# A change to a kernel

A Trainium2 kernel in raw Bass. Each change is traced through the code before it is run; then its result is given, and at the end why.

## The inputs

From the reference program:

~~~python
kernel_name = 'mk_vit_tower_cls_d1_tok_img1024_r4_7347ae'
~~~

The reference program's inputs, by name, type and shape:

~~~text
x: float32 [16, 3, 112, 112]
cls_tok: float32 [1, 1, 256]
L0_tok_W: float32 [256, 768]
L0_attn_Wq: float32 [256, 256]
L0_attn_bq: float32 [256]
L0_attn_Wk: float32 [256, 256]
L0_attn_bk: float32 [256]
L0_attn_Wv: float32 [256, 256]
L0_attn_bv: float32 [256]
L0_attn_Wo: float32 [256, 256]
L0_attn_bo: float32 [256]
L0_ffn_gate_w: float32 [16, 256]
L0_ffn_w_gate: float32 [16, 256, 128]
L0_ffn_w_up: float32 [16, 256, 128]
L0_ffn_w_down: float32 [16, 128, 256]
L0_ffn_ws_gate: float32 [256, 128]
L0_ffn_ws_up: float32 [256, 128]
L0_ffn_ws_down: float32 [128, 256]
~~~

## The kernel

This version passes the check below. Parts that the changes do not touch are left out, as marked.

~~~python
from contextlib import ExitStack
import concourse.bass as bass
from concourse import mybir
F32 = mybir.dt.float32
BF16 = mybir.dt.bfloat16
ALU = mybir.AluOpType
ACT = mybir.ActivationFunctionType
AX = mybir.AxisListType
P = 128
BATCH = 16
SEQ = 50
DIM = 256
KD = DIM // P
HEADS = 16
HD = DIM // HEADS
TILES = BATCH // 2
TT = 2 * SEQ
SECOND = 64
ROWS = SECOND + SEQ
TOKENS = BATCH * SEQ
PATCH_IN = 768
KP = PATCH_IN // P
EXPERTS = 16
NEXP = EXPERTS + 1
FF = 128
WEXP = KD * 2 * FF + DIM
PAIRS = HEADS // 2
GROUPS = P // (2 * HD)
VCOL = 2 * HD + 2
HALF_TILES = TILES // 2
HALF = HALF_TILES * TT
EPS = 1e-5
SLOTS = 2 * TOKENS
BLOCKS = (SLOTS - EXPERTS) // P + EXPERTS
ROW = DIM + 1
UNROLL = 4
STORE = 4
FULL = TOKENS // P + 1
SWAP = [(i // HD) * HD + (i + HD // 2) % HD for i in range(32)]
def vit_block(nc, x_patches, w_patch, cls_rows, w_q, w_k, w_v, w_o, biases, bo_row,
              w_experts, w_route, c_rope, c_ident, c_mask, c_spread, c_kmask, c_vmask, c_ones,
              c_iota, c_power, c_before, c_limits, c_targets, sorted_x, expert_out, out):
    with ExitStack() as ctx:
        def sb(name, shape, dt=F32):
            return ctx.enter_context(nc.sbuf_tensor(name, shape, dt))
        def sem(name):
            return ctx.enter_context(nc.semaphore(name))
        bank = [ctx.enter_context(nc.psum_tensor(f"bank{i}", [P, 512], F32)) for i in range(4)]
        score_ps = ctx.enter_context(nc.psum_tensor("score_ps", [P, GROUPS, 512], F32))
# ... lines 50 to 55 left out
        wo = sb("wo", [P, KD, DIM])
        bias = sb("bias", [P, 6])
        bo = sb("bo", [TT, DIM])
        wexp = sb("wexp", [P, NEXP * WEXP])
        wroute = sb("wroute", [P, KD, EXPERTS])
# ... lines 61 to 71 left out
        hb = sb("hb", [TT, TILES, DIM])
# ... lines 73 to 76 left out
        hln = sb("hln", [TT, 2, DIM])
        hlnT = sb("hlnT", [P, KD, TILES, TT])
        hlnD = sb("hlnD", [P, KD, BATCH, 2, SEQ])
        qb = sb("qb", [P, 2, HALF])
        qc = sb("qc", [P, 2, HALF])
        qs = sb("qs", [P, 2, HALF])
        qr = sb("qr", [P, 2, HALF])
        kf = sb("kf", [P, 2, HALF])
        qT = sb("qT", [P, KD, TILES, TT])
        kM = sb("kM", [P, KD, 2, TILES, TT])
        vbd = sb("vbd", [TT, BATCH, PAIRS, VCOL])
        spare = xp[0:ROWS, :, :].rearrange("p t d -> p (t d)")
# ... lines 89 to 92 left out
        rinv = sb("rinv", [ROWS, HEADS])
        attn = sb("attn", [ROWS, 2, DIM])
        attnT = sb("attnT", [P, KD, TILES, TT])
        keys_space = kM[:, :, :, :, :].rearrange("p c i t s -> p (c i t s)")
        hrows = keys_space[0:TT, 0:TILES * ROW].rearrange("p (t d) -> p t d", t=TILES)
        xr = keys_space[:, TILES * ROW:(TILES + UNROLL) * ROW].rearrange("p (t d) -> p t d", t=UNROLL)
        hrows2 = spare[0:TT, 0:TILES * ROW].rearrange("p (t d) -> p t d", t=TILES)
        query_space = qT[:, :, :, :].rearrange("p c t s -> p (c t s)")
        yr = query_space[:, 0:UNROLL * DIM].rearrange("p (t d) -> p t d", t=UNROLL)
        xT = query_space[:, UNROLL * DIM:(UNROLL + 2) * DIM].rearrange("p (n d) -> p n d", n=2)
        gathered = vbd[:, :, :, :].rearrange("p b n v -> p (b n v)")[:, 0:2 * TILES * DIM].rearrange(
            "p (t i d) -> p t i d", t=TILES, i=2)
        values_space = hlnD[:, :, :, :, :].rearrange("p c b i s -> p (c b i s)")
        sg_shared = values_space[:, 0:TOKENS].rearrange("p (n s) -> p n s", n=2)
        act_shared = values_space[:, TOKENS:2 * TOKENS].rearrange("p (n s) -> p n s", n=2)
        sg = sb("sg", [P, 2, FF])
        act_rows = sb("act_rows", [P, 2, FF])
        actT = sb("actT", [P, 2, P])
# ... lines 111 to 113 left out
        before = sb("before", [TT, P])
# ... lines 115 to 124 left out
        ge = sb("ge", [TT, TILES, EXPERTS])
# ... lines 126 to 141 left out
        hb_ready = sem("hb_ready")
# ... lines 143 to 145 left out
        hln_ready = sem("hln_ready")
        lnT_done = sem("lnT_done")
        hlnT_ready = sem("hlnT_ready")
        hlnD_ready = sem("hlnD_ready")
# ... lines 150 to 153 left out
        kM_ready = sem("kM_ready")
        v_done = sem("v_done")
# ... lines 156 to 161 left out
        ptev_act = sem("ptev_act")
        ptev_dve = sem("ptev_dve")
        o_done = sem("o_done")
        o_ready = sem("o_ready")
        ot_done = sem("ot_done")
        attnT_ready = sem("attnT_ready")
        wo_done = sem("wo_done")
        h2_ready = sem("h2_ready")
        gate_done = sem("gate_done")
        gexp_ready = sem("gexp_ready")
# ... lines 172 to 180 left out
        silu_shared = sem("silu_shared")
# ... lines 182 to 191 left out
        hrows2_ready = sem("hrows2_ready")
# ... lines 193 to 203 left out
        def in_blocks(engine, step, head=None):
# ... lines 205 to 217 left out
        def runs(known, stage):
            return known is None or stage <= known < BLOCKS + stage
        def later_than(known, stage, back):
            return known is None or known - stage >= back
        lnT_ps = [bank[2], bank[3]]
        def tile_scores():
            return score_ps[0:ROWS, :, 0:4 * SEQ].rearrange("p g (s k) -> p g s k", k=SEQ)
        @block.sync
        def _(sp):
# ... lines 227 to 256 left out
            def step(i, m, n, known):
                if runs(known, 0):
                    if later_than(known, 0, UNROLL):
                        sp.wait_ge(xT_done, m - UNROLL + 1)
                        sp.wait_ge(target_ready, m - UNROLL + 1)
                    sp.dma_start(xr[:, n, :], sorted_x[bass.ds(m * P, P), :]).then_inc(xr_in[n], 16)
# ... lines 263 to 273 left out
        def _(pool):
# ... lines 275 to 278 left out
            for n in range(TILES):
                pool.wait_ge(ve_ready, n + 1)
                nc.gpsimd.tensor_tensor(rstd[:, n:n + 1], ve[:, n:n + 1], power[:, :], ALU.pow).then_inc(rstd_ready, 1)
            pool.wait_ge(small_in, 16 * 9)
            pool.wait_ge(h_ready, TILES)
            for t in range(TILES):
                nc.gpsimd.tensor_tensor(hb[:, t, :], h[:, t, :], bo[:, :], ALU.add).then_inc(hb_ready, 1)
            for j in range(8):
                pool.wait_ge(qb_ready, j + 1)
                cos = rope[:, 0:1, :].to_broadcast([P, HALF // SEQ, SEQ])
                nc.gpsimd.tensor_tensor(qc[:, j % 2, :].rearrange("p (b s) -> p b s", s=SEQ),
                                        qb[:, j % 2, :].rearrange("p (b s) -> p b s", s=SEQ),
                                        cos, ALU.mult).then_inc(qc_ready, 1)
            pool.wait_ge(table_in, 48)
            pool.wait_ge(o_done, TILES)
            for i, rows in enumerate((hrows, hrows2)):
                nc.gpsimd.tensor_copy(rows[:, :, DIM:ROW], targets[:, i, :].rearrange("p (t o) -> p t o", o=1)).then_inc(rows_marked, 1)
            for n in range(TILES, 2 * TILES):
                pool.wait_ge(ve_ready, n + 1)
                nc.gpsimd.tensor_tensor(rstd[:, n:n + 1], ve[:, n:n + 1], power[:, :], ALU.pow).then_inc(rstd_ready, 1)
            pool.wait_ge(rows_marked, 2)
            pool.wait_ge(sorted_zeroed, 16)
            pool.wait_ge(slots_ready, 1)
            pool.wait_ge(hln_ready, 2 * TILES)
            for i, rows in enumerate((hrows, hrows2)):
                if i:
                    pool.wait_ge(hrows2_ready, TILES)
                for t in range(TILES):
                    nc.gpsimd.indirect_dma_start(
                        out=sorted_x, out_offset=bass.IndirectOffsetOnAxis(slot_i[:, i, t:t + 1], 0),
                        in_=rows[:, t, :], in_offset=None).then_inc(scattered, 16)
            def step(i, m, n, known):
                if runs(known, 4):
                    j = m - 4
                    pool.wait_ge(target_ready, j + 1)
                    pool.wait_ge(y_ready, j + 1)
                    nc.gpsimd.indirect_dma_start(
                        out=expert_out, out_offset=bass.IndirectOffsetOnAxis(target_i[:, n:n + 1], 0),
                        in_=yr[:, n, :], in_offset=None, bounds_check=SLOTS - 1, oob_is_err=False).then_inc(y_out[n], 16)
                if runs(known, 1):
                    s = (n - 1) % UNROLL
                    loads = i + 1 if n >= 1 else i
                    pool.wait_ge(xr_in[s], 16 * loads)
                    if later_than(known, 1, UNROLL):
                        pool.wait_ge(y_out[s], 16 * (loads - 1))
                    nc.gpsimd.tensor_copy(target_i[:, s:s + 1], xr[:, s, DIM:ROW]).then_inc(target_ready, 1)
# ... lines 325 to 327 left out
        def _(act):
# ... lines 329 to 335 left out
            def mask_keys(j):
                half, c = j // 4, (j % 4) // 2
                act.wait_ge(rope_done, j + 1)
                for i in range(2):
                    dst = kM[:, c, i, half * HALF_TILES:(half + 1) * HALF_TILES, :].rearrange("p t s -> p (t s)")
                    nc.scalar.activation(dst, kf[:, (j // 2) % 2, :], ACT.Copy,
                                         scale=kmask[:, i:i + 1]).then_inc(kM_ready, 1)
            for j in range(8):
                act.wait_ge(proj_done, j + 1)
                if j >= 2:
                    act.wait_ge(rope_done, j - 1)
                nc.scalar.activation(qb[:, j % 2, :], bank[j % 2][:, 0:HALF], ACT.Identity,
                                     bias=bias[:, (j % 4):(j % 4) + 1]).then_inc(qb_ready, 1)
# ... lines 349 to 351 left out
            def exponentials(t):
                act.wait_ge(shift_done, t + 1)
                if t >= 2:
                    act.wait_ge(pt_done, 2 * (t - 1))
                nc.scalar.activation(probs[:, t % 2, :], shifted[:, t % 2, :], ACT.Exp).then_inc(exp_done, 1)
            exponentials(0)
            for t in range(TILES + 2):
                if t + 1 < TILES:
                    exponentials(t + 1)
                if t < TILES:
                    act.wait_ge(pt_done, 2 * t + 1)
                    if t >= 2:
                        act.wait_ge(o_done, t - 1)
                    nc.scalar.copy(probsT[:, t % 2, 0:GROUPS, :],
                                   bank[0][0:TT, 0:GROUPS * ROWS].rearrange("p (n q) -> p n q", n=GROUPS)).then_inc(ptev_act, 1)
                if t >= 2:
                    u = t - 2
                    act.wait_ge(ot_done, u + 1)
                    for c in range(KD):
                        src = bank[3][:, c * ROWS:c * ROWS + ROWS]
                        for b in range(2):
                            nc.scalar.activation(attnT[:, c, u, b * SEQ:(b + 1) * SEQ],
                                                 src[:, b * SECOND:b * SECOND + SEQ], ACT.Identity,
                                                 bias=bias[:, 4 + c:5 + c]).then_inc(attnT_ready, 1)
            for t in range(TILES):
                act.wait_ge(lnT_done, TILES + t + 1)
                nc.scalar.copy(hlnT[:, :, t, :],
                               lnT_ps[t % 2][:, 0:KD * TT].rearrange("p (c s) -> p c s", c=KD)).then_inc(hlnT_ready, 1)
            for t in range(TILES):
                act.wait_ge(hln_ready, TILES + t + 1)
                nc.scalar.copy(hrows2[:, t, 0:DIM], hrows[:, t, 0:DIM]).then_inc(hrows2_ready, 1)
            act.wait_ge(gate_done, TILES)
            nc.scalar.activation(ge[:, :, :].rearrange("p t e -> p (t e)"), score_ps[0:TT, 0, 0:TILES * EXPERTS],
                                 ACT.Exp, scale=-1.0).then_inc(gexp_ready, 1)
            for half in range(2):
                act.wait_ge(gu_shared, half + 1)
                nc.scalar.activation(sg_shared[:, half, :], bank[2 * half][:, 0:HALF], ACT.Silu).then_inc(silu_shared, 1)
            def step(i, m, n, known):
                if runs(known, 1):
                    j = m - 1
                    act.wait_ge(gu_done, j + 1)
                    if later_than(known, 1, 2):
                        act.wait_ge(act_ready, j - 1)
                    nc.scalar.activation(sg[:, (n - 1) % 2, :], bank[2 + (n - 1) % 2][:, 0:FF],
                                         ACT.Silu).then_inc(silu_ready, 1)
                if runs(known, 2):
                    j = m - 2
                    act.wait_ge(actT_done, j + 1)
                    if later_than(known, 2, 2):
                        act.wait_ge(y_done, j - 1)
                    nc.scalar.copy(actT[:, n % 2, :], score_ps[:, n % 2, 0:P]).then_inc(actT_ready, 1)
            in_blocks(act, step)
        @block.vector
        def _(dve):
            steps = [0]
            def in_order(instruction):
                steps[0] += 1
                instruction.then_inc(dve_step, 1)
                dve.wait_ge(dve_step, steps[0])
            def statistics(n, rows):
                in_order(nc.vector.bn_stats(stats[:, :], rows))
                in_order(nc.vector.bn_aggr(mv[:, n, :], stats[:, :]))
                nc.vector.tensor_scalar_add(ve[:, n:n + 1], mv[:, n, 1:2], EPS).then_inc(ve_ready, 1)
            def normalise(n, t):
                dve.wait_ge(rstd_ready, n + 1)
                if 2 <= n < TILES:
                    dve.wait_ge(lnT_done, n - 1)
                rows = hln[:, t % 2, :] if n < TILES else hrows[:, t, :]
                if n >= TILES:
                    rows = rows[:, 0:DIM]
                nc.vector.tensor_scalar(rows, h[:, t, :], mv[:, n, 0:1], rstd[:, n:n + 1],
                                        ALU.subtract, ALU.mult).then_inc(hln_ready, 1)
# ... lines 424 to 451 left out
            for b in range(BATCH):
                dve.wait_ge(v_done, b + 1)
                nc.vector.tensor_tensor(vbd[:, b, :, 0:2 * HD],
                                        bank[2 + b % 2][0:TT, 0:DIM].rearrange("p (n d) -> p n d", n=PAIRS),
                                        vmask[:, :].rearrange("p (n d) -> p n d", n=PAIRS), ALU.mult).then_inc(v_ready, 1)
            def shift(t):
                dve.wait_ge(s_done, t + 1)
                in_order(nc.vector.tensor_reduce(mx[:, :].rearrange("p (g s) -> p g s", g=GROUPS), tile_scores(),
                                                 AX.X, ALU.max))
                if t >= 2:
                    dve.wait_ge(exp_done, t - 1)
                nc.vector.tensor_tensor(
                    shifted[:, t % 2, :].rearrange("p (g s k) -> p g s k", g=GROUPS, k=SEQ), tile_scores(),
                    mx[:, :].rearrange("p (g s o) -> p g s o", g=GROUPS, o=1).to_broadcast([ROWS, GROUPS, 4, SEQ]),
                    ALU.subtract).then_inc(shift_done, 1)
            shift(0)
            for t in range(TILES + 1):
                if t + 1 < TILES:
                    shift(t + 1)
                if t < TILES:
                    dve.wait_ge(pt_done, 2 * t + 2)
                    if t >= 2:
                        dve.wait_ge(o_done, t - 1)
                    nc.vector.tensor_copy(probsT[:, t % 2, GROUPS:PAIRS, :],
                                          bank[1][0:TT, 0:GROUPS * ROWS].rearrange("p (n q) -> p n q", n=GROUPS)).then_inc(ptev_dve, 1)
                if t >= 1:
                    u = t - 1
                    dve.wait_ge(o_done, u + 1)
                    outs = bank[2][0:ROWS, 0:PAIRS * VCOL].rearrange("p (n v) -> p n v", v=VCOL)
                    in_order(nc.vector.reciprocal(rinv[:, :].rearrange("p (n i) -> p n i", i=2), outs[:, :, 2 * HD:VCOL]))
                    if u >= 2:
                        dve.wait_ge(ot_done, u - 1)
                    nc.vector.tensor_tensor(
                        attn[:, u % 2, :].rearrange("p (n i d) -> p n i d", i=2, d=HD),
                        outs[:, :, 0:2 * HD].rearrange("p n (i d) -> p n i d", i=2),
                        rinv[:, :].rearrange("p (n i o) -> p n i o", i=2, o=1).to_broadcast([ROWS, PAIRS, 2, HD]),
                        ALU.mult).then_inc(o_ready, 1)
            dve.wait_ge(hb_ready, TILES)
            for t in range(TILES + 1):
                if t < TILES:
                    dve.wait_ge(wo_done, t + 1)
                    nc.vector.tensor_tensor(h[:, t, :], bank[t % 2][0:TT, 0:DIM], hb[:, t, :], ALU.add).then_inc(h2_ready, 1)
                    dve.wait_ge(h2_ready, t + 1)
                    statistics(TILES + t, h[:, t, :])
                if t >= 1:
                    normalise(TILES + t - 1, t - 1)
            dve.wait_ge(gexp_ready, 1)
            in_order(nc.vector.tensor_scalar_add(ge[:, :, :], ge[:, :, :], 1.0))
            in_order(nc.vector.reciprocal(gs[:, :, :], ge[:, :, :]))
            wide = [TT, TILES, EXPERTS]
            def column(i):
                return top[:, i, :].rearrange("p (t o) -> p t o", o=1).to_broadcast(wide)
            iotas = iota[:, :].rearrange("p (o e) -> p o e", o=1).to_broadcast(wide)
            def choose(i, onehot):
                in_order(nc.vector.tensor_reduce(top[:, i, :], gs[:, :, :], AX.X, ALU.max))
                in_order(nc.vector.tensor_tensor(rtmp[:, :, :], gs[:, :, :], column(i), ALU.is_equal))
                in_order(nc.vector.tensor_tensor(rtmp[:, :, :], rtmp[:, :, :], iotas, ALU.mult))
                in_order(nc.vector.tensor_reduce(top[:, i + 2, :], rtmp[:, :, :], AX.X, ALU.min))
                in_order(nc.vector.tensor_tensor(onehot[:, :, :], iotas, column(i + 2), ALU.is_equal))
            choose(0, one1)
            in_order(nc.vector.scalar_tensor_tensor(gs[:, :, :], one1[:, :, :], -4.0, gs[:, :, :], ALU.mult, ALU.add))
            choose(1, one2)
            nc.vector.tensor_tensor(chosen[:, :, :], one1[:, :, :], one2[:, :, :], ALU.add).then_inc(chosen_ready, 1)
            in_order(nc.vector.tensor_tensor(top[:, 4, :], top[:, 0, :], top[:, 1, :], ALU.add))
            in_order(nc.vector.tensor_scalar_add(top[:, 4, :], top[:, 4, :], 1e-20))
# ... lines 517 to 519 left out
                in_order(nc.vector.tensor_scalar_mul(top[:, 6 + i, :], top[:, 6 + i, :], 2.5))
            def shared_product(half):
                dve.wait_ge(silu_shared, half + 1)
                nc.vector.tensor_tensor(act_shared[:, half, :], sg_shared[:, half, :], bank[2 * half + 1][:, 0:HALF],
                                        ALU.mult).then_inc(act_shared_ready, 1)
            shared_product(0)
            dve.wait_ge(ranks_done, 1)
# ... lines 527 to 554 left out
            def step(i, m, n, known):
                if runs(known, 0):
                    dve.wait_ge(xT_done, m + 1)
                    if later_than(known, 0, 2):
                        dve.wait_ge(gu_done, m - 1)
                    nc.vector.tensor_copy(xT[:, n % 2, :], bank[n % 2][:, 0:DIM]).then_inc(xT_ready, 1)
                if runs(known, 1):
                    j = m - 1
                    dve.wait_ge(silu_ready, j + 1)
                    if later_than(known, 1, 2):
                        dve.wait_ge(actT_done, j - 1)
                    nc.vector.tensor_tensor(act_rows[:, (n - 1) % 2, :], sg[:, (n - 1) % 2, :],
                                            bank[2 + (n - 1) % 2][:, FF:2 * FF], ALU.mult).then_inc(act_ready, 1)
                if runs(known, 3):
                    j = m - 3
                    s = (n - 3) % UNROLL
                    dve.wait_ge(y_done, j + 1)
                    uses = i if n >= 3 else i - 1
                    if later_than(known, 3, UNROLL):
                        dve.wait_ge(y_out[s], 16 * uses)
                    nc.vector.tensor_copy(yr[:, s, :], score_ps[:, 2 + (n - 3) % 2, 0:DIM]).then_inc(y_ready, 1)
            in_blocks(dve, step)
            for t in range(TILES):
                dve.wait_ge(gathered_in[t], 16)
                for i in range(2):
                    if i:
                        dve.wait_ge(acc_ready, 2 * t + 1)
                    nc.vector.scalar_tensor_tensor(h[:, t, :], gathered[:, t, i, :], top[:, 6 + i, t:t + 1], h[:, t, :],
                                                   ALU.mult, ALU.add).then_inc(acc_ready, 1)
        @block.tensor
        def _(pe):
            def transposes(n):
                t = n % TILES
                pe.wait_ge(hln_ready, n + 1)
                if n >= TILES + 2:
                    pe.wait_ge(hlnT_ready, n - TILES - 1)
                elif 2 <= n < TILES:
                    pe.wait_ge(hlnD_ready, KD * (n - 1))
                rows = hln[:, t % 2, :] if n < TILES else hrows[:, t, :]
                for c in range(KD):
                    last = nc.tensor.transpose(lnT_ps[t % 2][:, c * TT:(c + 1) * TT], rows[:, c * P:(c + 1) * P],
                                               ident[0:TT, 0:TT])
                last.then_inc(lnT_done, 1)
            pe.wait_ge(wp_in, 16)
            pe.wait_ge(ident_in, 16)
            for t in range(TILES + 2):
                if t < TILES:
# ... lines 602 to 604 left out
                    for k in range(KP):
                        last = nc.tensor.matmul(bank[t % 2][0:TT, 0:DIM], xp[:, t, k * TT:(k + 1) * TT], wp[:, k, :],
                                                start=(k == 0), stop=(k == KP - 1))
                    last.then_inc(tok_done, 1)
                if t >= 2:
                    transposes(t - 2)
# ... lines 611 to 633 left out
            def scores(t):
                if t >= 1:
                    pe.wait_ge(shift_done, t)
                for g in range(GROUPS):
                    nc.tensor.matmul(score_ps[0:ROWS, g, 0:4 * SEQ], spread[:, :], mask[:, :],
                                     start=True, stop=False, skip_group_check=True)
                for c in range(KD):
                    for b in range(2):
                        for g in range(GROUPS):
                            rows = slice(2 * HD * g, 2 * HD * (g + 1))
                            last = nc.tensor.matmul(
                                score_ps[b * SECOND:b * SECOND + SEQ, g, c * 2 * SEQ:(c + 1) * 2 * SEQ],
                                qT[rows, c, t, b * SEQ:(b + 1) * SEQ], kM[rows, c, :, t, b * SEQ:(b + 1) * SEQ],
                                start=False, stop=True, skip_group_check=True)
                last.then_inc(s_done, 1)
            def transposed_probs(t):
                pe.wait_ge(exp_done, t + 1)
                for c in range(KD):
                    if t >= 1:
                        pe.wait_ge((ptev_act, ptev_dve)[c], t)
                    for g in range(GROUPS):
                        col = (g * KD + c) * 2 * SEQ
                        last = nc.tensor.transpose(bank[c][0:TT, g * ROWS:(g + 1) * ROWS],
                                                   probs[:, t % 2, col:col + 2 * SEQ], ident[0:ROWS, 0:ROWS])
                    last.then_inc(pt_done, 1)
            def weighted_values(t):
                pe.wait_ge(ptev_act, t + 1)
                pe.wait_ge(ptev_dve, t + 1)
                if t >= 1:
                    pe.wait_ge(o_ready, t)
                for b in range(2):
                    width = SECOND if b == 0 else SEQ
                    for n in range(PAIRS):
                        last = nc.tensor.matmul(bank[2][b * SECOND:b * SECOND + width, n * VCOL:(n + 1) * VCOL],
                                                probsT[:, t % 2, n, b * SECOND:b * SECOND + width],
                                                vbd[:, 2 * t + b, n, :], start=True, stop=True)
                last.then_inc(o_done, 1)
            def transposed_outputs(t):
                pe.wait_ge(o_ready, t + 1)
                if t >= 1:
                    pe.wait_ge(attnT_ready, 4 * t)
                for c in range(KD):
                    last = nc.tensor.transpose(bank[3][:, c * ROWS:(c + 1) * ROWS], attn[:, t % 2, c * P:(c + 1) * P],
                                               ident[0:ROWS, 0:ROWS])
                last.then_inc(ot_done, 1)
            scores(0)
            pe.wait_ge(v_ready, BATCH)
            pe.wait_ge(ones_in, 16)
            for t in range(TILES + 2):
                if t + 1 < TILES:
                    scores(t + 1)
                if t < TILES:
                    transposed_probs(t)
                if 1 <= t <= TILES:
                    weighted_values(t - 1)
                if t >= 2:
                    transposed_outputs(t - 2)
            def gate(t):
                pe.wait_ge(hlnT_ready, t + 1)
                for k in range(KD):
                    last = nc.tensor.matmul(score_ps[0:TT, 0, t * EXPERTS:(t + 1) * EXPERTS], hlnT[:, k, t, :],
                                            wroute[:, k, :], start=(k == 0), stop=(k == KD - 1))
                last.then_inc(gate_done, 1)
            pe.wait_ge(attnT_ready, 4 * TILES)
            for t in range(TILES + 3):
                if t < TILES:
                    if t >= 2:
                        pe.wait_ge(h2_ready, t - 1)
                    for k in range(KD):
                        last = nc.tensor.matmul(bank[t % 2][0:TT, 0:DIM], attnT[:, k, t, :], wo[:, k, :],
                                                start=(k == 0), stop=(k == KD - 1))
                    last.then_inc(wo_done, 1)
                if 2 <= t < TILES + 2:
                    transposes(TILES + t - 2)
                if t >= 3:
                    gate(t - 3)
            pe.wait_ge(wexp_in, 16)
            pe.wait_ge(h2_ready, TILES)
            pe.wait_ge(hlnT_ready, TILES)
            shared = EXPERTS * WEXP
            for half in range(2):
                for v in range(2):
                    for k in range(KD):
                        at = shared + (2 * k + v) * FF
                        last = nc.tensor.matmul(bank[2 * half + v][:, 0:HALF], wexp[:, at:at + FF],
                                                hlnT[:, k, half * HALF_TILES:(half + 1) * HALF_TILES, :],
                                                start=(k == 0), stop=(k == KD - 1))
                last.then_inc(gu_shared, 1)
            pe.wait_ge(chosen_ready, 1)
            pe.wait_ge(table_in, 48)
# ... lines 724 to 726 left out
            for t in range(TILES):
                n = TILES - t
                last = nc.tensor.matmul(ranks_ps[:, t + 1:TILES + 1, :], ones[:, :],
                                        chosen[:, t:t + 1, :].to_broadcast([TT, n, EXPERTS]),
                                        start=False, stop=(t == TILES - 1), skip_group_check=True)
            last.then_inc(ranks_done, 1)
            for t in range(TILES):
                pe.wait_ge(act_shared_ready, t // HALF_TILES + 1)
# ... lines 735 to 743 left out
            def load_owners(i, known):
                first, count = (0, UNROLL - 1) if known == 0 else (i * UNROLL - 3, UNROLL + 2)
                if known == BLOCKS:
                    count = 3
                _, values = nc.values_load_multi_w_load_instructions(
                    owner_i[0:1, bass.ds(first, count)], engines=[mybir.EngineType.PE],
                    min_val=0, max_val=(EXPERTS - 1) * WEXP)
                for n in range(UNROLL):
                    for back in (1, 3):
                        at = n - back + (0 if known == 0 else 3)
                        owners[n, back] = values[at] if 0 <= at < count else None
            def step(i, m, n, known):
                if runs(known, 0):
                    pe.wait_ge(xr_in[n], 16 * (i + 1))
                    if later_than(known, 0, 2):
                        pe.wait_ge(xT_ready, m - 1)
                    for k in range(KD):
                        last = nc.tensor.transpose(bank[n % 2][:, k * P:(k + 1) * P], xr[:, n, k * P:(k + 1) * P],
                                                   ident[:, :])
                    last.then_inc(xT_done, 1)
                if runs(known, 1):
                    j = m - 1
                    at = owners[n, 1]
                    pe.wait_ge(xT_ready, j + 1)
                    if later_than(known, 1, 2):
                        pe.wait_ge(act_ready, j - 1)
                    for k in range(KD):
                        last = nc.tensor.matmul(bank[2 + (n - 1) % 2][:, 0:2 * FF], xT[:, (n - 1) % 2, k * P:(k + 1) * P],
                                                wexp[:, bass.ds(at + k * 2 * FF, 2 * FF)],
                                                start=(k == 0), stop=(k == KD - 1))
                    last.then_inc(gu_done, 1)
                if runs(known, 2):
                    j = m - 2
                    pe.wait_ge(act_ready, j + 1)
                    if later_than(known, 2, 2):
                        pe.wait_ge(actT_ready, j - 1)
                    nc.tensor.transpose(score_ps[:, n % 2, 0:P], act_rows[:, n % 2, :], ident[:, :]).then_inc(actT_done, 1)
                if runs(known, 3):
                    j = m - 3
                    at = owners[n, 3]
                    pe.wait_ge(actT_ready, j + 1)
                    if later_than(known, 3, 2):
                        pe.wait_ge(y_ready, j - 1)
                    nc.tensor.matmul(score_ps[:, 2 + (n - 3) % 2, 0:DIM], actT[:, (n - 3) % 2, :],
                                     wexp[:, bass.ds(at + KD * 2 * FF, DIM)],
                                     start=True, stop=True).then_inc(y_done, 1)
            in_blocks(pe, step, load_owners)
def laid_out(inputs):
    import numpy as np
    def f(name):
        return np.asarray(inputs[name])
# ... lines 795 to 797 left out
    rows = np.zeros((BATCH, SEQ, PATCH_IN), np.float32)
# ... lines 799 to 803 left out
    def projection(name):
        return f(name).T.reshape(KD, P, DIM).transpose(1, 0, 2)
    bq, bk, bv = (f(f"L0_attn_b{n}").reshape(KD, P) for n in "qkv")
    biases = np.stack([bq[0], bk[0], bq[1], bk[1], bv[0], bv[1]], axis=1)
    gate = np.concatenate([f("L0_ffn_w_gate"), f("L0_ffn_ws_gate")[None]]).reshape(NEXP, KD, P, FF)
    up = np.concatenate([f("L0_ffn_w_up"), f("L0_ffn_ws_up")[None]]).reshape(NEXP, KD, P, FF)
    down = np.concatenate([f("L0_ffn_w_down"), f("L0_ffn_ws_down")[None]])
    both = np.concatenate([gate, up], axis=3).transpose(2, 0, 1, 3).reshape(P, NEXP, KD * 2 * FF)
# ... lines 812 to 817 left out
    c_rope = np.stack([np.tile(np.cos(angle).T, (P // HD, 1)), np.tile((np.sin(angle) * sign).T, (P // HD, 1))], axis=1)
    later = np.arange(SEQ)[None, :] > np.arange(SEQ)[:, None]
    c_mask = np.tile(np.where(later, -1e30, 0.0), (1, 4))
# ... lines 821 to 827 left out
    c_ones = np.tile(np.stack([~second_half, second_half], axis=1) * 1.0, (1, BATCH * PAIRS))
    c_iota = np.tile(np.arange(EXPERTS) - EXPERTS, (TT, 1))
# ... lines 830 to 842 left out
def kernel(**inputs):
    import concourse.bacc as bacc
    from concourse.bass_utils import run_bass_kernel_spmd
    nc = bacc.Bacc("TRN2", target_bir_lowering=False, num_devices=1)
    arrays = laid_out(inputs)
    args = [nc.dram_tensor(n, a.shape, F32, kind="ExternalInput").ap() for n, a in arrays.items()]
    args.append(nc.dram_tensor("sorted_x", (BLOCKS * P, ROW), F32, kind="Internal").ap())
    args.append(nc.dram_tensor("expert_out", (SLOTS, DIM), F32, kind="Internal").ap())
    out = nc.dram_tensor("out", (TOKENS, DIM), F32, kind="ExternalOutput").ap()
    vit_block(nc, *args, out)
    result = run_bass_kernel_spmd(nc, [arrays], core_ids=[0])
    return result.results[0]["out"].reshape(BATCH, SEQ, DIM)
~~~

## The check

Each version is built for the chip and then run in the instruction-level simulator with its race detector on. The run must end, and the outputs must be finite and agree with the reference within bounds. A version can fail by a data race, a semaphore race, a deadlock, NaN or inf, wrong values, a read of memory that it has not written, or a refusal by the build. The simulator fills memory that was never written with NaN and refuses most reads of bytes that still belong to an earlier tile. The race detector takes semaphore waits and drains, with what follows from them, as order. Queue order serves between TensorE's matmuls and transposes, except in the row-tile case below; on another engine it does not order a compute instruction's write after an earlier compute instruction's read, whatever the distance. It also counts as data races, when nothing orders them, two engines on one PSUM bank and 32-partition quadrant, reads included; two matmuls from different row tiles of one tiling mode into one bank and quadrant; and two Pool instructions in which different Q7 cores both read or both write the same 16 partitions, the cores being counted from each operand's start partition. A wait on an engine's compute instruction covers its earlier compute instructions. Most reads of SBUF or PSUM bytes last written under another tensor's name are refused, padding included.

## Change 1, to the kernel above

~~~diff
--- before.py
+++ after.py
@@ -77,11 +77,8 @@
         hln = sb("hln", [TT, 2, DIM])
         hlnT = sb("hlnT", [P, KD, TILES, TT])
         hlnD = sb("hlnD", [P, KD, BATCH, 2, SEQ])
-        qb = sb("qb", [P, 2, HALF])
-        qc = sb("qc", [P, 2, HALF])
-        qs = sb("qs", [P, 2, HALF])
-        qr = sb("qr", [P, 2, HALF])
-        kf = sb("kf", [P, 2, HALF])
+        rope_space = sb("rope_space", [P, 5, 2, HALF])
+        qb, qc, qs, qr, kf = (rope_space[:, n, :, :] for n in range(5))
         qT = sb("qT", [P, KD, TILES, TT])
         kM = sb("kM", [P, KD, 2, TILES, TT])
         vbd = sb("vbd", [TT, BATCH, PAIRS, VCOL])
@@ -94,17 +91,18 @@
         attn = sb("attn", [ROWS, 2, DIM])
         attnT = sb("attnT", [P, KD, TILES, TT])
         keys_space = kM[:, :, :, :, :].rearrange("p c i t s -> p (c i t s)")
-        hrows = keys_space[0:TT, 0:TILES * ROW].rearrange("p (t d) -> p t d", t=TILES)
-        xr = keys_space[:, TILES * ROW:(TILES + UNROLL) * ROW].rearrange("p (t d) -> p t d", t=UNROLL)
-        hrows2 = spare[0:TT, 0:TILES * ROW].rearrange("p (t d) -> p t d", t=TILES)
+        xr = keys_space[:, 0:UNROLL * ROW].rearrange("p (t d) -> p t d", t=UNROLL)
         query_space = qT[:, :, :, :].rearrange("p c t s -> p (c t s)")
         yr = query_space[:, 0:UNROLL * DIM].rearrange("p (t d) -> p t d", t=UNROLL)
         xT = query_space[:, UNROLL * DIM:(UNROLL + 2) * DIM].rearrange("p (n d) -> p n d", n=2)
         gathered = vbd[:, :, :, :].rearrange("p b n v -> p (b n v)")[:, 0:2 * TILES * DIM].rearrange(
             "p (t i d) -> p t i d", t=TILES, i=2)
         values_space = hlnD[:, :, :, :, :].rearrange("p c b i s -> p (c b i s)")
-        sg_shared = values_space[:, 0:TOKENS].rearrange("p (n s) -> p n s", n=2)
-        act_shared = values_space[:, TOKENS:2 * TOKENS].rearrange("p (n s) -> p n s", n=2)
+        hrows = values_space[0:TT, 0:TILES * ROW].rearrange("p (t d) -> p t d", t=TILES)
+        rotated = rope_space[:, :, :, :].rearrange("p a n s -> p (a n s)")
+        hrows2 = rotated[0:TT, 0:TILES * ROW].rearrange("p (t d) -> p t d", t=TILES)
+        sg_shared = rotated[:, TILES * ROW:TILES * ROW + TOKENS].rearrange("p (n s) -> p n s", n=2)
+        act_shared = rotated[:, TILES * ROW + TOKENS:TILES * ROW + 2 * TOKENS].rearrange("p (n s) -> p n s", n=2)
         sg = sb("sg", [P, 2, FF])
         act_rows = sb("act_rows", [P, 2, FF])
         actT = sb("actT", [P, 2, P])
@@ -220,6 +218,10 @@
         def later_than(known, stage, back):
             return known is None or known - stage >= back
         lnT_ps = [bank[2], bank[3]]
+        outputs_ps = bank[2][0:ROWS, 0:PAIRS * VCOL].rearrange("p (n v) -> p n v", v=VCOL)
+        norm2T_ps = bank[2][:, PAIRS * VCOL:PAIRS * VCOL + KD * TT]
+        wo_ps = bank[3][0:TT, KD * ROWS:KD * ROWS + DIM]
+        gate_ps = bank[0][0:TT, GROUPS * ROWS:GROUPS * ROWS + EXPERTS]
         def tile_scores():
             return score_ps[0:ROWS, :, 0:4 * SEQ].rearrange("p g (s k) -> p g s k", k=SEQ)
         @block.sync
@@ -290,12 +292,19 @@
                                         qb[:, j % 2, :].rearrange("p (b s) -> p b s", s=SEQ),
                                         cos, ALU.mult).then_inc(qc_ready, 1)
             pool.wait_ge(table_in, 48)
-            pool.wait_ge(o_done, TILES)
+            pool.wait_ge(kM_ready, 8)
+            pool.wait_ge(v_done, BATCH)
             for i, rows in enumerate((hrows, hrows2)):
                 nc.gpsimd.tensor_copy(rows[:, :, DIM:ROW], targets[:, i, :].rearrange("p (t o) -> p t o", o=1)).then_inc(rows_marked, 1)
+            def copy_row(t):
+                pool.wait_ge(hln_ready, TILES + t + 1)
+                nc.gpsimd.tensor_copy(hrows2[:, t, 0:DIM], hrows[:, t, 0:DIM]).then_inc(hrows2_ready, 1)
             for n in range(TILES, 2 * TILES):
                 pool.wait_ge(ve_ready, n + 1)
                 nc.gpsimd.tensor_tensor(rstd[:, n:n + 1], ve[:, n:n + 1], power[:, :], ALU.pow).then_inc(rstd_ready, 1)
+                if n > TILES:
+                    copy_row(n - TILES - 1)
+            copy_row(TILES - 1)
             pool.wait_ge(rows_marked, 2)
             pool.wait_ge(sorted_zeroed, 16)
             pool.wait_ge(slots_ready, 1)
@@ -355,7 +364,11 @@
                     act.wait_ge(pt_done, 2 * (t - 1))
                 nc.scalar.activation(probs[:, t % 2, :], shifted[:, t % 2, :], ACT.Exp).then_inc(exp_done, 1)
             exponentials(0)
-            for t in range(TILES + 2):
+            for t in range(TILES + 5):
+                if 4 <= t < TILES + 4:
+                    act.wait_ge(lnT_done, TILES + t - 4 + 1)
+                    nc.scalar.copy(hlnT[:, :, t - 4, :],
+                                   norm2T_ps.rearrange("p (c s) -> p c s", c=KD)).then_inc(hlnT_ready, 1)
                 if t + 1 < TILES:
                     exponentials(t + 1)
                 if t < TILES:
@@ -364,7 +377,10 @@
                         act.wait_ge(o_done, t - 1)
                     nc.scalar.copy(probsT[:, t % 2, 0:GROUPS, :],
                                    bank[0][0:TT, 0:GROUPS * ROWS].rearrange("p (n q) -> p n q", n=GROUPS)).then_inc(ptev_act, 1)
-                if t >= 2:
+                if t >= 5:
+                    act.wait_ge(gate_done, t - 5 + 1)
+                    nc.scalar.activation(ge[:, t - 5, :], gate_ps, ACT.Exp, scale=-1.0).then_inc(gexp_ready, 1)
+                if 2 <= t < TILES + 2:
                     u = t - 2
                     act.wait_ge(ot_done, u + 1)
                     for c in range(KD):
@@ -373,16 +389,6 @@
                             nc.scalar.activation(attnT[:, c, u, b * SEQ:(b + 1) * SEQ],
                                                  src[:, b * SECOND:b * SECOND + SEQ], ACT.Identity,
                                                  bias=bias[:, 4 + c:5 + c]).then_inc(attnT_ready, 1)
-            for t in range(TILES):
-                act.wait_ge(lnT_done, TILES + t + 1)
-                nc.scalar.copy(hlnT[:, :, t, :],
-                               lnT_ps[t % 2][:, 0:KD * TT].rearrange("p (c s) -> p c s", c=KD)).then_inc(hlnT_ready, 1)
-            for t in range(TILES):
-                act.wait_ge(hln_ready, TILES + t + 1)
-                nc.scalar.copy(hrows2[:, t, 0:DIM], hrows[:, t, 0:DIM]).then_inc(hrows2_ready, 1)
-            act.wait_ge(gate_done, TILES)
-            nc.scalar.activation(ge[:, :, :].rearrange("p t e -> p (t e)"), score_ps[0:TT, 0, 0:TILES * EXPERTS],
-                                 ACT.Exp, scale=-1.0).then_inc(gexp_ready, 1)
             for half in range(2):
                 act.wait_ge(gu_shared, half + 1)
                 nc.scalar.activation(sg_shared[:, half, :], bank[2 * half][:, 0:HALF], ACT.Silu).then_inc(silu_shared, 1)
@@ -464,38 +470,39 @@
                     shifted[:, t % 2, :].rearrange("p (g s k) -> p g s k", g=GROUPS, k=SEQ), tile_scores(),
                     mx[:, :].rearrange("p (g s o) -> p g s o", g=GROUPS, o=1).to_broadcast([ROWS, GROUPS, 4, SEQ]),
                     ALU.subtract).then_inc(shift_done, 1)
+            def project_residual(t):
+                dve.wait_ge(wo_done, t + 1)
+                nc.vector.tensor_tensor(h[:, t, :], wo_ps, hb[:, t, :], ALU.add).then_inc(h2_ready, 1)
+                dve.wait_ge(h2_ready, t + 1)
+                statistics(TILES + t, h[:, t, :])
+            def normalised_outputs(t):
+                dve.wait_ge(o_done, t + 1)
+                in_order(nc.vector.reciprocal(rinv[:, :].rearrange("p (n i) -> p n i", i=2), outputs_ps[:, :, 2 * HD:VCOL]))
+                if t >= 2:
+                    dve.wait_ge(ot_done, t - 1)
+                nc.vector.tensor_tensor(
+                    attn[:, t % 2, :].rearrange("p (n i d) -> p n i d", i=2, d=HD),
+                    outputs_ps[:, :, 0:2 * HD].rearrange("p n (i d) -> p n i d", i=2),
+                    rinv[:, :].rearrange("p (n i o) -> p n i o", i=2, o=1).to_broadcast([ROWS, PAIRS, 2, HD]),
+                    ALU.mult).then_inc(o_ready, 1)
             shift(0)
-            for t in range(TILES + 1):
+            dve.wait_ge(hb_ready, TILES)
+            for t in range(TILES + 3):
                 if t + 1 < TILES:
                     shift(t + 1)
+                if 3 <= t:
+                    project_residual(t - 3)
                 if t < TILES:
                     dve.wait_ge(pt_done, 2 * t + 2)
                     if t >= 2:
                         dve.wait_ge(o_done, t - 1)
                     nc.vector.tensor_copy(probsT[:, t % 2, GROUPS:PAIRS, :],
                                           bank[1][0:TT, 0:GROUPS * ROWS].rearrange("p (n q) -> p n q", n=GROUPS)).then_inc(ptev_dve, 1)
-                if t >= 1:
-                    u = t - 1
-                    dve.wait_ge(o_done, u + 1)
-                    outs = bank[2][0:ROWS, 0:PAIRS * VCOL].rearrange("p (n v) -> p n v", v=VCOL)
-                    in_order(nc.vector.reciprocal(rinv[:, :].rearrange("p (n i) -> p n i", i=2), outs[:, :, 2 * HD:VCOL]))
-                    if u >= 2:
-                        dve.wait_ge(ot_done, u - 1)
-                    nc.vector.tensor_tensor(
-                        attn[:, u % 2, :].rearrange("p (n i d) -> p n i d", i=2, d=HD),
-                        outs[:, :, 0:2 * HD].rearrange("p n (i d) -> p n i d", i=2),
-                        rinv[:, :].rearrange("p (n i o) -> p n i o", i=2, o=1).to_broadcast([ROWS, PAIRS, 2, HD]),
-                        ALU.mult).then_inc(o_ready, 1)
-            dve.wait_ge(hb_ready, TILES)
-            for t in range(TILES + 1):
-                if t < TILES:
-                    dve.wait_ge(wo_done, t + 1)
-                    nc.vector.tensor_tensor(h[:, t, :], bank[t % 2][0:TT, 0:DIM], hb[:, t, :], ALU.add).then_inc(h2_ready, 1)
-                    dve.wait_ge(h2_ready, t + 1)
-                    statistics(TILES + t, h[:, t, :])
-                if t >= 1:
-                    normalise(TILES + t - 1, t - 1)
-            dve.wait_ge(gexp_ready, 1)
+                if 1 <= t <= TILES:
+                    normalised_outputs(t - 1)
+                if 3 <= t:
+                    normalise(TILES + t - 3, t - 3)
+            dve.wait_ge(gexp_ready, TILES)
             in_order(nc.vector.tensor_scalar_add(ge[:, :, :], ge[:, :, :], 1.0))
             in_order(nc.vector.reciprocal(gs[:, :, :], ge[:, :, :]))
             wide = [TT, TILES, EXPERTS]
@@ -586,13 +593,16 @@
             def transposes(n):
                 t = n % TILES
                 pe.wait_ge(hln_ready, n + 1)
-                if n >= TILES + 2:
-                    pe.wait_ge(hlnT_ready, n - TILES - 1)
-                elif 2 <= n < TILES:
-                    pe.wait_ge(hlnD_ready, KD * (n - 1))
-                rows = hln[:, t % 2, :] if n < TILES else hrows[:, t, :]
+                if n >= TILES:
+                    if t + 2 <= TILES:
+                        pe.wait_ge(o_ready, t + 2 + 1)
+                    rows, dst = hrows[:, t, :], norm2T_ps
+                else:
+                    if n >= 2:
+                        pe.wait_ge(hlnD_ready, KD * (n - 1))
+                    rows, dst = hln[:, t % 2, :], lnT_ps[t % 2]
                 for c in range(KD):
-                    last = nc.tensor.transpose(lnT_ps[t % 2][:, c * TT:(c + 1) * TT], rows[:, c * P:(c + 1) * P],
+                    last = nc.tensor.transpose(dst[:, c * TT:(c + 1) * TT], rows[:, c * P:(c + 1) * P],
                                                ident[0:TT, 0:TT])
                 last.then_inc(lnT_done, 1)
             pe.wait_ge(wp_in, 16)
@@ -651,6 +661,8 @@
                 for c in range(KD):
                     if t >= 1:
                         pe.wait_ge((ptev_act, ptev_dve)[c], t)
+                    if c == 0 and t >= 6:
+                        pe.wait_ge(gexp_ready, t - 5)
                     for g in range(GROUPS):
                         col = (g * KD + c) * 2 * SEQ
                         last = nc.tensor.transpose(bank[c][0:TT, g * ROWS:(g + 1) * ROWS],
@@ -661,6 +673,8 @@
                 pe.wait_ge(ptev_dve, t + 1)
                 if t >= 1:
                     pe.wait_ge(o_ready, t)
+                if t >= 3:
+                    pe.wait_ge(hlnT_ready, t - 2)
                 for b in range(2):
                     width = SECOND if b == 0 else SEQ
                     for n in range(PAIRS):
@@ -672,41 +686,42 @@
                 pe.wait_ge(o_ready, t + 1)
                 if t >= 1:
                     pe.wait_ge(attnT_ready, 4 * t)
+                    pe.wait_ge(h2_ready, t - 1) if t >= 2 else None
                 for c in range(KD):
                     last = nc.tensor.transpose(bank[3][:, c * ROWS:(c + 1) * ROWS], attn[:, t % 2, c * P:(c + 1) * P],
                                                ident[0:ROWS, 0:ROWS])
                 last.then_inc(ot_done, 1)
+            def output_projection(t):
+                pe.wait_ge(attnT_ready, 4 * (t + 1))
+                for k in range(KD):
+                    last = nc.tensor.matmul(wo_ps, attnT[:, k, t, :], wo[:, k, :], start=(k == 0), stop=(k == KD - 1))
+                last.then_inc(wo_done, 1)
+            def gate(t):
+                pe.wait_ge(hlnT_ready, t + 1)
+                pe.wait_ge(ptev_act, min(t + 5, TILES))
+                if t >= 1:
+                    pe.wait_ge(gexp_ready, t)
+                for k in range(KD):
+                    last = nc.tensor.matmul(gate_ps, hlnT[:, k, t, :], wroute[:, k, :], start=(k == 0), stop=(k == KD - 1))
+                last.then_inc(gate_done, 1)
             scores(0)
             pe.wait_ge(v_ready, BATCH)
             pe.wait_ge(ones_in, 16)
-            for t in range(TILES + 2):
+            for t in range(TILES + 5):
                 if t + 1 < TILES:
                     scores(t + 1)
+                if 4 <= t < TILES + 4:
+                    transposes(TILES + t - 4)
+                if 3 <= t < TILES + 3:
+                    output_projection(t - 3)
+                if t >= 5:
+                    gate(t - 5)
                 if t < TILES:
                     transposed_probs(t)
                 if 1 <= t <= TILES:
                     weighted_values(t - 1)
-                if t >= 2:
+                if 2 <= t < TILES + 2:
                     transposed_outputs(t - 2)
-            def gate(t):
-                pe.wait_ge(hlnT_ready, t + 1)
-                for k in range(KD):
-                    last = nc.tensor.matmul(score_ps[0:TT, 0, t * EXPERTS:(t + 1) * EXPERTS], hlnT[:, k, t, :],
-                                            wroute[:, k, :], start=(k == 0), stop=(k == KD - 1))
-                last.then_inc(gate_done, 1)
-            pe.wait_ge(attnT_ready, 4 * TILES)
-            for t in range(TILES + 3):
-                if t < TILES:
-                    if t >= 2:
-                        pe.wait_ge(h2_ready, t - 1)
-                    for k in range(KD):
-                        last = nc.tensor.matmul(bank[t % 2][0:TT, 0:DIM], attnT[:, k, t, :], wo[:, k, :],
-                                                start=(k == 0), stop=(k == KD - 1))
-                    last.then_inc(wo_done, 1)
-                if 2 <= t < TILES + 2:
-                    transposes(TILES + t - 2)
-                if t >= 3:
-                    gate(t - 3)
             pe.wait_ge(wexp_in, 16)
             pe.wait_ge(h2_ready, TILES)
             pe.wait_ge(hlnT_ready, TILES)
~~~

### Trace

1. The hunks in order.
 - Five rope buffers become views of one tensor, `rope_space`.
 - `hrows` moves from `kM` to `hlnD`, `hrows2` from `xp` to `rope_space`, `sg_shared` and `act_shared` from `hlnD` to `rope_space`, and `xr` to the start of `kM`.
 - PSUM views `outputs_ps` and `norm2T_ps` (bank 2), `wo_ps` (bank 3) and `gate_ps` (bank 0) are added.
 - Pool marks rows after `kM_ready` 8 and `v_done` 16, and `copy_row` takes the `hrows2` copies from Activation.
 - Activation folds the `hlnT` copies and a per-tile gate exponential into its attention loop.
 - Vector folds `project_residual` and `normalise` into its loop and waits for `gexp_ready` 8.
 - PE's `transposes` gets a new destination and an `o_ready` wait. Waits on `gexp_ready`, `hlnT_ready` and `h2_ready` are added, and the projection, second-norm transposes and gate join the attention loop.

2. Sizes. `rope_space` holds 5·2·400 = 4000 floats per partition, as the five tensors did. `hrows2` takes 0..2056, `sg_shared` 2056..2856, `act_shared` 2856..3656, so all fit. `hrows` takes 2056 of `hlnD`'s 3200, and `xr` 1028 of `kM`'s 3200. In PSUM, 8·34 + 200 = 472, 228 + 256 = 484 and 456 + 16 = 472 columns, each at most 512. Space and bounds close.

3. Could the marking overwrite live rope data? `mask_keys` makes two `kM_ready` increments for each of four key halves, 8 in all. The last follows `act.wait_ge(rope_done, j + 1)`. Pool's `pool.wait_ge(kM_ready, 8)` therefore follows the rope work and the last `kf` read. `pool.wait_ge(v_done, BATCH)` covers PE's reads of `hlnD`, and Vector has itself waited for `v_done` 16 before it writes `hrows`. Some rope lines are left out, and this order rests on them as well as on printed waits.

4. Pool copies. `copy_row(t)` waits for `hln_ready` 9 + t, reads `hrows` and writes columns 0:256 of `hrows2`, both in SBUF, both from partition 0, as the marker does. Column 256 is separate. In trip n = 9, pow(9) needs `project_residual(1)`, which Vector runs after `normalise(8, 0)`; `copy_row(0)` then has its data. The scatter waits for `hrows2_ready` 8. This closes.

5. Bank 0. PE's gate(u) in trip T = u + 5 waits for `ptev_act` min(T, 8) and `gexp_ready` u, so Activation's earlier reads are over. `transposed_probs(T)` comes next. Activation's exponential of gate(u) comes after its own wait for `pt_done` 2T + 1. In trip T = 6, transposed_probs(6) waits for `gexp_ready` 1, which is gate(0)'s exponential, read in trip 5. Inside the loop bank 0 closes.

6. Bank 0 after the loop. Gate(7) runs in trip 12 and Activation's exponential of it reads `gate_ps`. PE goes on with `wexp_in`, `h2_ready` 8 and `hlnT_ready` 8, then writes `bank[2 * half + v][:, 0:HALF]`, which is bank 0 for half 0. The eighth `hlnT` copy is in Activation's trip 11, before the exponential of trip 12. No wait for `gexp_ready` 8 stands in between. This is an unordered read and write of one bank and quadrant, a PSUM conflict, if the run gets there.

7. Bank 3 in the loop. In trip T PE issues `output_projection(T - 3)` and later `transposed_outputs(T - 2)`, both into bank 3. Vector reads `wo_ps` of tile T − 3 in `project_residual(T - 3)`, in its own trip T. Does PE wait for that read before the transposes?
 - With u = T − 2, the line is `pe.wait_ge(h2_ready, t - 1) if t >= 2 else None`, so the value is T − 3, which covers tiles 0 to T − 4 only. For u = 1 there is no such wait at all.
 - Trip T = 3: output_projection(0) increments `wo_done` to 1. Vector may then read bank 3, after shift(4).
 - PE's remaining waits before transposed_outputs(1): `exp_done` 4, `ptev_act` 3, `ptev_dve` 3 and `o_ready` 2, then `attnT_ready` 4. On Vector, `ptev_dve` 3 and `o_ready` 2 both come from its trip 2, ahead of project_residual(0). `exp_done` 4 leads back to shift(3), also trip 2. `attnT_ready` 4 leads back to transposed_outputs(0).
 - Nothing therefore orders Vector's read of bank 3 columns 228..484 before PE's write of columns 0..228. Rows 0..99 against 0..127 share all four quadrants. The Trainium skill's PSUM page says a collision goes by bank and quadrant, disjoint columns included.
 - A middle trip, T = 6: transposed_outputs(4) waits for `h2_ready` 3, tiles 0 to 2, while tile 3 is the one being read. `transposes(10)` earlier in the trip waits for `hln_ready` 11, which is tile 2. The gap is the same.
 This is a finding: a bank conflict first met in trip 3.

8. Is `output_projection(T - 3)` itself safe against the read of tile T − 4? `transposes(TILES + T - 4)` just before it waits for `hln_ready`, and `normalise` of T − 4 follows that read. `attnT_ready` 4(T − 2) covers Activation's reads. This closes from T = 4.

9. Bank 2. transposes(8 + u), u = T − 4, waits for `o_ready` u + 3 = T − 1, which is the normalisation of tile T − 2, the last one written there. `weighted_values(T - 1)` waits for `hlnT_ready` T − 3, the copy of u. The order holds, but the count needs the end of the loop. `if t + 2 <= TILES` admits t = 6, and the wait is then for `t + 2 + 1` = 9. Vector's printed increments come from `normalised_outputs(t - 1)` for 1 <= t <= 8, eight in all. PE therefore waits for ever in trip T = 10, unless a left-out line increments `o_ready`; none is indicated.

10. Rank. The hang of step 9 is met in trip 10 of PE's loop, and step 6 lies beyond it, so that race is not reached. The bank 3 conflict of step 7 is met in trip 3 and rests on order alone, not on timing. The race detector takes semaphore waits and drains, with what follows from them, as order, and none orders these two accesses. The forecast is a data race on bank 3 between Vector's residual read and PE's output transposes. The hang on `o_ready` 9 is the chief alternative, should races be reported only after a run that ends.

Verdict before the run: it fails with a data race (chance of passing: 2 in 100).

### Result

The version failed with a data race.

~~~text
PsumBankConflict: PSUM bank conflict (core 0): PE WRITE(bank3) and the earlier DVE READ(bank3) both use PSUM bank 3, partitions 0-31, and nothing orders them: the earlier instruction is DVE instruction #100 and engine PE is only synchronized with DVE instructions through #97.
Prior Instruction I-1037 : DVE TensorTensor wait:S[wo_done]>=1 out=[dt.float32@h_set:[[2048, 100], [1, 256]]] in=[dt.float32@bank3_set+228:[[512, 100], [1, 256]], dt.float32@hb_set:[[2048, 100], [1, 256]]] op=AluOpType.add  update:S[h2_ready]++1
Current Instruction I-1810 :  PE Matmult wait:S[attnT_ready]>=4 out=[dt.float32@bank3_set:[[512, 128], [1, 114]]] in=[dt.float32@ident_set:[[128, 114], [1, 114]], dt.float32@attn_set+256:[[512, 114], [1, 128]]] start_tensor_calc=True stop_tensor_calc=True is_transpose=True tile_size=(128, 128) tile_position=(0, 0) 
~~~

## Trying a fix

Step 7 found it: DVE #100 is `project_residual(0)` reading bank 3, I-1810 is `transposed_outputs(1)` after `attnT_ready` 4. PE must wait for `h2_ready` t. Steps 6 and 9 need mending too, as does `transposes(14)`, unordered after Activation's copy of tile 5 from bank 2.

~~~diff
--- before.py
+++ after.py
@@ -595,6 +595,8 @@
                 pe.wait_ge(hln_ready, n + 1)
                 if n >= TILES:
-                    if t + 2 <= TILES:
+                    if t + 2 < TILES:
                         pe.wait_ge(o_ready, t + 2 + 1)
+                    if t >= 1:
+                        pe.wait_ge(hlnT_ready, t)
                     rows, dst = hrows[:, t, :], norm2T_ps
                 else:
@@ -687,5 +689,5 @@
                 if t >= 1:
                     pe.wait_ge(attnT_ready, 4 * t)
-                    pe.wait_ge(h2_ready, t - 1) if t >= 2 else None
+                    pe.wait_ge(h2_ready, t)
                 for c in range(KD):
                     last = nc.tensor.transpose(bank[3][:, c * ROWS:(c + 1) * ROWS], attn[:, t % 2, c * P:(c + 1) * P],
@@ -726,4 +728,5 @@
             pe.wait_ge(h2_ready, TILES)
             pe.wait_ge(hlnT_ready, TILES)
+            pe.wait_ge(gexp_ready, TILES)
             shared = EXPERTS * WEXP
             for half in range(2):
~~~

In trip T, `h2_ready` T - 2 comes from `project_residual(T - 3)`, which of PE's work in that trip needs only scores and the projection PE has already issued, so no cycle arises. `o_ready` is now asked for at most 8. The added `hlnT_ready` t waits for Activation's previous trip, and `gexp_ready` 8 precedes Activation's wait for `gu_shared`. Bank 0, 2 and 3 accesses then close. The remaining risk is a left-out line that depended on the old placement of the moved buffers. Chance of passing: 83 in 100.

The patched version passed the check.

The run confirms that the four added or corrected waits together pass; the patched version was not run on a chip. No run tested one hunk alone, so the need for each rests on the code. The patch cures the bank 3 fault and keeps the whole change. It gives up PE's overlap of the first shared product with the last gate exponential. The product into `bank[1]` could be issued before that wait instead.

## Why change 1 failed

The rule that decides, in the message and the Trainium skill's PSUM page, goes by bank and quadrant, disjoint columns included. The page reports error 1004 when such accesses overlap, and mostly wrong data for the reader, so a run on a chip would be harmed whenever the two coincide. Before the change the residual used `bank[t % 2]`, after `pe.wait_ge(attnT_ready, 4 * TILES)`, so Vector's read never shared bank 3 with these transposes.

The trace in hindsight. Step 7 decided it.

Step 9 is false in "The order holds": `weighted_values` ends at trip 8 with `hlnT_ready` 5. In trips 10 and 11 the second-norm transposes of tiles 6 and 7 need `hlnT_ready` 6 and 7, but `gate` has made PE wait only for 5 and 6. The first hunk of the patch adds that wait.

The two further faults that the trace named showed in no run, since the failing run stopped earlier, but the code supports both. In the patched version step 9's wait for a ninth `o_ready` is gone through `if t + 2 < TILES`; the wait for 8 in trip 9 still covers tile 6. Step 6's bank 0 race after the loop is gone through `pe.wait_ge(gexp_ready, TILES)`.

To carry over. When a software-pipelined loop puts two results into the same bank and quadrant of PSUM, check for each writer that it is ordered after the other result's latest read by another engine, in the first trip as well as the middle, and that this order still holds in the drain trips after one stage has ended.
